# A change to a kernel

A Trainium2 kernel in raw Bass. Each change is traced through the code before it is run; then its result is given, and at the end why.

## The inputs

From the reference program:

~~~python
kernel_name = 'mk_gnn_preln_d4_gnn_r8_98f856'
~~~

The reference program's inputs, by name, type and shape:

~~~text
x: float32 [6250, 256]
src: int32 [100000]
dst: int32 [100000]
edge_type_11: int32 [100000]
L0_gnn_W_l: float32 [256, 256]
L0_gnn_W_r: float32 [256, 256]
L0_gnn_att: float32 [4, 64]
L0_gnn_bias: float32 [256]
L0_gnn_W1: float32 [256, 256]
L0_gnn_b1: float32 [256]
L0_gnn_W2: float32 [256, 256]
L0_gnn_b2: float32 [256]
L0_gnn_gamma1: float32 [256]
L0_gnn_beta1: float32 [256]
L0_gnn_gamma2: float32 [256]
L0_gnn_beta2: float32 [256]
L1_gnn_weight: float32 [256, 256]
L1_gnn_bias: float32 [256]
L1_gnn_alpha: float32 [11, 1]
L2_gnn_W1_msg: float32 [256, 256]
L2_gnn_b1_msg: float32 [256]
L2_gnn_W1_self: float32 [256, 256]
L2_gnn_b1_self: float32 [256]
L2_gnn_W2_msg: float32 [256, 256]
L2_gnn_b2_msg: float32 [256]
L2_gnn_W2_self: float32 [256, 256]
L2_gnn_b2_self: float32 [256]
L3_gnn_W_u: float32 [8, 256]
L3_gnn_b_u: float32 [8]
L3_gnn_W_v: float32 [8, 256]
~~~

## The kernel

This version passes the check below. Parts that the changes do not touch are left out, as marked.

~~~python
# ... lines 1 to 4 stand in the diff
F32 = mybir.dt.float32
I32 = mybir.dt.int32
BF16 = mybir.dt.bfloat16
ALU = mybir.AluOpType
ACT = mybir.ActivationFunctionType
AX = mybir.AxisListType
P = 128
N, D, E = (6250, 256, 100000)
NT = -(-N // P)
NP = NT * P
TAIL = N - (NT - 1) * P
ET = 784
EP = ET * P
PAIRS = ET // 2
NV = PAIRS + NT - 1
S = 2 * NV
SB = -(-S // P)
SP_ = SB * P
VP = SP_ // 2
VG = 4
NU = NV // VG
GS = 2 * VG
EG = 4
NEG = ET // EG
RG, RG0 = (6, 8)
EROWS = ET - (SB - 1) * P
HEADS0, HEADS3 = (4, 8)
WT = D + HEADS3
RELS = 11
LN_EPS = BN_EPS = 1e-05
BIG = 1e+30
GT = 7
ND = NP + P
RING = 4
CHAINS = 8
assert NV % VG == 0 and ET % 8 == 0 and NT == GT * GT and (TAIL > 0) and EROWS > 0
class Count:
    def __init__(self, sem):
        self.sem, self.base = (sem, 0)
class U:
    def __init__(self, val, c):
        self.val, self.c = (val, c)
class Turn:
    def __init__(self, val, c, total, inside):
        self.val, self.c, self.total, self.inside = val, c, total, inside
    def has(self, lag):
        return self.inside or 0 <= self.c - lag < self.total
    def at(self, lag):
        return U(self.val - lag, self.c - lag)
def turns(eng, total, body, lag, steady=None):
    first = -(-lag // body) * body
    loops = max(0, ((steady or total) - first) // body)
    if loops < 2:
        first, loops = total + lag, 0
    for v in range(first):
        yield Turn(v, v, total, False)
    if loops:
        with eng.Fori(0, loops) as i:
            for k in range(body):
                yield Turn(i * body + (first + k), first + k, total, True)
        for v in range(first + loops * body, total + lag):
            yield Turn(v, v, total, False)
def build(nc, t, out):
    with ExitStack() as top:
# ... lines 69 to 72 left out
        def sb(name, shape, dt=F32, ctx=top):
            return ctx.enter_context(nc.sbuf_tensor(own(name), shape, dt))
# ... lines 75 to 94 left out
        gidx = sb('gidx', [P, ET], I32)
        rel = sb('rel', [P, S])
        visits = sb('visits', [1, 5, VP], I32)
        node_of, pair_of, slot_of, group_of, slot0_of = (visits[0:1, k, :] for k in range(5))
        visits_by = sb('visits_by_group', [1, NEG], I32)
# ... lines 100 to 109 left out
        T0, T1, T2, T3 = (dram(f'table{i}', [NP, D]) for i in range(4))
        T4 = dram('table4', [NP, WT])
# ... lines 112 to 126 left out
        own_v, own_a, own_p = (sem(f's_own_{k}') for k in 'vap')
# ... lines 128 to 146 left out
        ring_free = [sem(f's_ring_free{b}') for b in range(RG0)]
# ... lines 148 to 150 left out
        def of_visits(eng, table, v0, regs, top):
            eng.load(regs, table[0:1, bass.ds(v0, len(regs))])
# ... lines 153 to 156 left out
        def at_tile(view, v):
            return view[:, bass.ds(v, 1), :].rearrange('p a c -> p (a c)')
# ... lines 159 to 169 left out
        with ExitStack() as ctx:
            pss = [bank(f'ps_m{i}', ctx) for i in range(2)]
            keys_i = part(A, 0, [ET]).bitcast(I32)
# ... lines 173 to 175 left out
            ers = sb('edge_rows_i', [P, SB, 3 * P], I32, ctx)
            ere = part(A, 2000, [SB, 2 * P]).bitcast(I32)
# ... lines 178 to 184 left out
            step_i = part(A, 9200, [SB]).bitcast(I32)
            et_i = part(A, 9300, [SB]).bitcast(I32)
# ... lines 187 to 193 left out
            with phase() as block:
                @block.sync
                def _(sp):
# ... lines 197 to 199 left out
                    sp.dma_start(ere[0:EROWS, SB - 1, :], t['edge_tiles'][(SB - 1) * P:ET, 0:2 * P]).then_inc(s_meta, 16)
# ... lines 201 to 225 left out
                def _(g):
                    g.memset(ident[:, :], 0.0).then_inc(own_p, 1)
                    g.wait_ge(own_p, 1)
                    g.sem_inc(own_p, -1)
# ... lines 230 to 233 left out
                    g.affine_select(out=ident[:, :], in_=ident[:, :], compare_op=ALU.not_equal, fill=1.0, base=0, pattern=[[-1, P]], channel_multiplier=1).then_inc(own_p, 1)
                    g.wait_ge(own_p, 1)
                    g.sem_inc(own_p, -1)
# ... lines 237 to 239 left out
                    top_edge = g.to_reg(ET - 1)
                    for c in range(SB):
                        g.indirect_dma_start(out=ers[:, c, :], out_offset=None, in_=t['edge_tiles'], in_offset=bass.IndirectOffsetOnAxis(ap=et_i[:, c:c + 1], axis=0), bounds_check=top_edge, oob_is_err=True).then_inc(s_tiles, 16)
# ... lines 243 to 245 left out
                def _(v):
# ... lines 247 to 301 left out
                    for c in range(SB):
                        n = min(P, ET - c * P)
                        v.wait_ge(tr_full[1], 1)
                        v.sem_inc(tr_full[1], -1)
                        v.tensor_copy(gidx[:, c * P:c * P + n], pss[1][:, 0:n])
# ... lines 307 to 311 left out
                    v.tensor_scalar(visits[0:1, 4, :], visits[0:1, 1, :], 2 * RG0 - 1, None, ALU.bitwise_and)
# ... lines 313 to 318 left out
                    v.scalar_tensor_tensor(out=visits[0:1, 2, :], in0=visits[0:1, 2, :], scalar=float(-2 * RG), in1=visits[0:1, 1, :], op0=ALU.mult, op1=ALU.add)
# ... lines 320 to 387 left out
        def ln_stats(view):
            with ExitStack() as ctx:
                st = sb('ln_parts', [P, NT, 6], F32, ctx)
                with phase() as block:
                    @block.vector
                    def _(v):
                        def stats(u):
                            v.bn_stats(st[:, bass.ds(u.val, 1), :].rearrange('p a c -> p (a c)'), at_tile(view, u.val))
# ... lines 396 to 431 left out
        def dense_loop(nsrc, ncols, wload, pre, post, mid_bias=False, nrows=0, save=None, beside=None, self_stages=(), gpsimd=None, prepare=None):
            with ExitStack() as ctx:
# ... lines 434 to 442 left out
                with phase() as block:
                    @block.sync
                    def _(sp):
# ... lines 446 to 450 left out
                        if save:
                            for g in range(GT):
                                sp.wait_ge(s_add.sem, 2 + (g + 1) * GT + s_add.base)
                                for table, view in save:
                                    sp.dma_start(table[g * GT * P:(g + 1) * GT * P, :].rearrange('(t p) c -> p t c', p=P), view[:, g * GT:(g + 1) * GT, :]).then_inc(s_st.sem, 16)
# ... lines 456 to 600 left out
        def ln_pre(view, keep=None):
            def pre(a, u, hs):
                scale, bias = (rstd[:, bass.ds(u.val, 1)], nmr[:, bass.ds(u.val, 1)])
# ... lines 604 to 611 left out
        def segment_softmax(LG, logits, heads, room, peak=None, beside=None, by_step=False):
# ... lines 613 to 624 left out
            with ExitStack() as ctx:
# ... lines 626 to 629 left out
                for h0 in range(0, heads, H):
                    mine = logits[:, :, h0:h0 + H]
                    with phase() as block:
# ... lines 633 to 698 left out
                        def _(v):
# ... lines 700 to 743 left out
                            for c in range(SB):
                                b = c % 2
                                full, free, from_ = (mid_full, src_free, psE) if by_step else (res_full, res_free, ps)
# ... lines 747 to 751 left out
                                v.sem_inc(free[b], 1)
# ... lines 753 to 878 left out
        def one_hot(v, hot, s):
            return v.tensor_scalar(hot, iota[:, :], rel[:, bass.ds(s, 1)], None, ALU.is_equal)
        def weighted_one_hot(v, hot, s, wgt):
            return v.tensor_scalar(hot, iota[:, :], rel[:, bass.ds(s, 1)], wgt[:, bass.ds(s, 1)], ALU.is_equal, ALU.mult)
        def rows_count(name, n=2):
            return [Count(sem(f's_rows_{name}{b}')) for b in range(n)]
        def add_visits(v, u, regs, acc, ps, width, nbank):
            nt = of_visits(v, node_of, u.val * VG, regs, NT - 1)
            for j in range(VG):
                v.wait_ge(step_full, 1)
                v.sem_inc(step_full, -1)
                v.wait_ge(s_add.sem, u.val * VG + (j + nbank) + s_add.base)
                dst_ = at_tile(acc, nt[j])
                v.tensor_tensor(dst_, dst_, ps[(u.c * VG + j) % nbank][:, 0:width], ALU.add).then_inc(s_add.sem, 1)
        def zero_acc(v, acc_flat, nbank):
            v.memset(acc_flat, 0.0).then_inc(own_v, 1)
            v.wait_ge(own_v, 1)
            v.sem_inc(own_v, -1)
            s_add_start(v, nbank)
        def s_add_start(v, nbank):
            v.sem_inc(s_add.sem, nbank)
        def landed_groups(sp, s_rows, used, unused, ring, keep=None, kept=None):
            behind = ring // 2
            def group(u):
                b = u.c % ring
                sp.wait_ge(s_rows[b].sem, (u.val - b) // ring * (16 * EG) + 16 * EG + s_rows[b].base)
                if keep:
                    keep(u, b)
                sp.sem_inc(s_landed.sem, 1)
            def release(u):
                b = u.c % ring
                done = sp.value_load(visits_by[0:1, bass.ds(u.val, 1)], min_val=1, max_val=NV)
                if kept:
                    kept(u, b)
                sp.wait_ge(used.sem, done + (used.base + unused))
                sp.sem_inc(ring_free[b], 1)
            for b in range(ring):
                sp.sem_inc(ring_free[b], 1)
            for t_ in turns(sp, NEG, ring, behind):
                if t_.has(0):
                    group(t_.at(0))
                if t_.has(behind):
                    release(t_.at(behind))
# ... lines 922 to 940 stand in the diff
                if fold:
                    parts = part(fold[1], 0, [2, CHAINS + 1, D])
                    total = part(fold[1], 2 * (CHAINS + 1) * D, [D])
                if own:
                    W = sb('own_weights', [P, 2, D], F32, ctx)
                    ownb = sb('own_bias', [P, D], F32, ctx)
                    h_tile = sb('own_tile', [P, D], F32, ctx)
                    hT = sb('own_T', [P, 2, P], F32, ctx)
                    psH = bank('ps_own_T', ctx)
                    psW = bank('ps_own', ctx)
                def beside(u):
                    return u.c % 2 == 0 and (not isinstance(u.val, int) or u.val // 2 < NT)
                with phase() as block:
                    @block.sync
                    def _(sp):
                        if weighted:
                            load(sp, wgt[:, :], wgt_d)
                        if fold:
                            for b in (0, 1):
                                load(sp, parts[:, b, CHAINS, :], bcast_row(fold[0]))
                        if own:
                            load(sp, W[:, :, :], kchunks(t[own[1]]))
                            load(sp, ownb[:, :], bcast_row(t[own[2]]))
                        if weighted or fold or own:
                            loaded(sp)
                            sp.sem_inc(aux_full[0], 1)
                            sp.sem_inc(aux_full[1], 1)
                        landed_groups(sp, s_rows, s_add, NB, RG)
                    @block.scalar
                    def _(a):
                        def sums_in(u):
                            b = u.c // 2 % 2
                            if beside(u):
                                a.wait_ge(src_free[b], 1)
                                a.sem_inc(src_free[b], -1)
                                a.dma_start(parts[:, b, 0:CHAINS, :], scat.rearrange('(k n) c -> n k c', k=CHAINS)[bass.ds(u.val * (P // 2), P), :, :]).then_inc(s_load[b].sem, 16)
                        def own_fill(u):
                            if beside(u):
                                a.activation(h_tile[:, :], at_tile(own[0], u.val // 2), ACT.Copy).then_inc(mid_full[0], 1)
                        def own_copyT(u):
                            if beside(u):
                                a.wait_ge(tr_full[0], 1)
                                a.sem_inc(tr_full[0], -1)
                                a.activation(hT[:, :, :].rearrange('p k n -> p (k n)'), psH[:, 0:2 * P], ACT.Copy).then_inc(lhs_full[0], 1)
                        if own:
                            for t_ in turns(a, NU, 2, 1, steady=2 * (NT - 1)):
                                if t_.has(0):
                                    own_fill(t_.at(0))
                                if t_.has(1):
                                    own_copyT(t_.at(1))
                        if fold:
                            for t_ in turns(a, 2 * NT, 4, 0):
# ... lines 993 to 999 stand in the diff
                        def multiply(u):
                            b = u.c % 2
                            slot = of_visits(te, slot_of, u.val * VG, slots, 2 * RG - 1)
                            group = of_visits(te, group_of, u.val * VG, groups, NEG)
                            te.wait_ge(hot_full[b], 1)
                            te.sem_inc(hot_full[b], -1)
                            for j in range(VG):
                                te.wait_ge(s_landed.sem, (group[j] & 255) + s_landed.base)
                                te.wait_ge(s_add.sem, u.val * VG + (j + 1) + s_add.base)
                                for k in (0, 1):
                                    x = te.matmul(ps[(u.c * VG + j) % NB][:, 0:width], hot[:, b, 2 * j + k, :], at_tile(G, slot[j] * 2 + k), start=k == 0, stop=k == 1)
                                x.then_inc(step_full, 1)
                        def own_trans(u):
                            if beside(u):
                                te.wait_ge(mid_full[0], 1)
                                te.sem_inc(mid_full[0], -1)
                                for k in (0, 1):
                                    x = te.transpose(psH[:, k * P:(k + 1) * P], h_tile[:, k * P:(k + 1) * P], ident[:, :])
                                x.then_inc(tr_full[0], 1)
                        def own_mm(u):
                            if beside(u):
                                te.wait_ge(lhs_full[0], 1)
                                te.sem_inc(lhs_full[0], -1)
                                for k in (0, 1):
                                    x = te.matmul(psW[:, 0:D], hT[:, k, :], W[:, k, :], start=k == 0, stop=k == 1)
                                x.then_inc(res_full[0], 1)
                        if own:
                            te.wait_ge(aux_full[1], 1)
                            te.sem_inc(aux_full[1], -1)
                            for t_ in turns(te, NU, 2, 0, steady=2 * (NT - 1)):
                                own_trans(t_.at(0))
                                multiply(t_.at(0))
                                own_mm(t_.at(0))
                        else:
                            if weighted:
                                te.wait_ge(aux_full[1], 1)
                                te.sem_inc(aux_full[1], -1)
                            for t_ in turns(te, NU, 2, 0):
                                multiply(t_.at(0))
                    @block.vector
                    def _(v):
                        regs = registers(v, f'nt_{name}', VG)
                        if width > D:
                            v.memset(G[:, :, D:width], 1.0).then_inc(own_v, 1)
# ... lines 1044 to 1052 left out
                        def hots(u):
                            b = u.c % 2
                            if weighted:
                                for j in range(GS):
                                    x = weighted_one_hot(v, hot[:, b, j, :], u.val * GS + j, wgt)
                            else:
                                for j in range(GS):
                                    x = one_hot(v, hot[:, b, j, :], u.val * GS + j)
# ... lines 1061 to 1083 left out
                        if fold:
                            for b in (0, 1):
                                v.sem_inc(src_free[b], 1)
                            for t_ in turns(v, NU, 4, 1, steady=2 * (NT - 1)):
                                if t_.has(0):
                                    hots(t_.at(0))
                                if t_.has(0):
                                    fold_sum(t_.at(0))
                                if t_.has(1):
                                    adds(t_.at(1))
                                if t_.has(0):
                                    fold_add(t_.at(0))
                            for b in (0, 1):
                                v.wait_ge(src_free[b], 1)
                                v.sem_inc(src_free[b], -1)
                        elif own:
                            for t_ in turns(v, NU, 2, 1, steady=2 * (NT - 1)):
                                if t_.has(0):
                                    hots(t_.at(0))
                                if t_.has(1):
                                    adds(t_.at(1))
                                if t_.has(1):
                                    own_out(t_.at(1))
                        else:
                            for t_ in turns(v, NU, 2, 1):
                                if t_.has(0):
                                    hots(t_.at(0))
                                if t_.has(1):
                                    adds(t_.at(1))
            s_add.base += NV + NB
            s_landed.base += NEG
            for b in range(RG):
                s_rows[b].base += 16 * EG * len(range(b, NEG, RG))
            if fold:
                for b in (0, 1):
                    s_load[b].base += 16 * len(range(b, NT, 2))
        def attention_fetch0(LG, attc, room):
            G = part(room, 0, [RG0 * EG, D])
            rows_by = part(room, RG0 * EG * D, [2, GS * P // 2]).bitcast(BF16)
            spread = part(room, RG0 * EG * D + GS * P, [2, GS * P])
            s_rows = rows_count('att0_', RG0)
            s_keep = [Count(sem(f's_keep{b}')) for b in range(RG0)]
# ... lines 1126 to 1131 stand in the diff
                psF = [bank(f'psF{b}', ctx) for b in (0, 1)]
                psL = [bank(f'psL{b}', ctx) for b in (0, 1)]
                with phase() as block:
                    @block.sync
                    def _(sp):
                        sp.wait_ge(ping, 1)
                        sp.sem_inc(ping, -1)
                        for h in range(HEADS0):
                            load(sp, attc[h % 2 * 64:h % 2 * 64 + 64, h // 2, h:h + 1], t['L0_gnn_att'][h:h + 1, :].rearrange('a c -> c a'), allow_slow_non_contiguous=True)
                        loaded(sp)
                        sp.sem_inc(pong, 1)
                        def keep(u, b):
                            sp.dma_start(Eb[bass.ds(u.val * 2, 2), :, :].rearrange('a p c -> p a c'), G[:, b * EG:(b + 1) * EG, :].rearrange('p (a k) c -> p a (k c)', k=2)).then_inc(s_keep[b].sem, 16)
                        def kept(u, b):
                            sp.wait_ge(s_keep[b].sem, (u.val - b) // RG0 * 16 + 16 + s_keep[b].base)
# ... lines 1147 to 1153 stand in the diff
                            if u.c % VG:
                                return
                            b = u.c // VG % 2
                            a.wait_ge(row_free[b], 1)
                            a.sem_inc(row_free[b], -1)
                            a.dma_start(rows_by[:, b, :], rrow_d[bass.ds(u.val * 2, GS), :].rearrange('(a q) e -> a (q e)', a=1).partition_broadcast(P).rearrange('p a e -> p (a e)')).then_inc(s_row_in[b], 16)
                        def copyF(u):
                            b = u.c % 2
                            a.wait_ge(mid_full[b], 1)
                            a.sem_inc(mid_full[b], -1)
                            a.activation(featT[:, b].rearrange('p k n -> p (k n)'), psF[b][:, :], ACT.Copy).then_inc(act_full[b], 1)
                        for t_ in turns(a, NV, 2 * VG, 9):
                            if t_.has(0):
                                rows_in(t_.at(0))
                            if t_.has(9):
                                copyF(t_.at(9))
                    @block.tensor
                    def _(te):
                        regs = registers(te, 'nt_att0', VG)
                        def fetch_xr(u):
                            b, ub = (u.c % 2, u.c // VG % 2)
                            if u.c % VG == 0:
                                te.wait_ge(hot_ready[ub], 1)
                                te.sem_inc(hot_ready[ub], -1)
                            nt = te.snap(regs[u.c % VG], min_val=0, max_val=NT - 1)
                            for k in (0, 1):
                                at = (u.c % VG * 2 + k) * P
                                x = te.matmul(psX[b][:, k * D:(k + 1) * D], spread[:, ub, at:at + P], at_tile(A256, nt), start=True, stop=True)
                            x.then_inc(res_full[b], 1)
                        def load_nt(u):
                            if u.c % VG == 0:
                                te.load(regs, node_of[0:1, bass.ds(u.val, VG)])
                        def transF(u):
                            b = u.c % 2
                            te.wait_ge(src_full[b], 1)
                            te.sem_inc(src_full[b], -1)
                            for k in range(4):
                                x = te.transpose(psF[b][:, k * P:(k + 1) * P], feat[:, b, k * P:(k + 1) * P], ident[:, :])
                            x.then_inc(mid_full[b], 1)
                        def logit(u):
                            b, gb = (u.c % 2, u.c // VG % 2)
                            te.wait_ge(act_full[b], 1)
                            te.sem_inc(act_full[b], -1)
# ... lines 1197 to 1217 left out
                    def _(v):
# ... lines 1219 to 1240 left out
                        def feats(u):
                            b = u.c % 2
                            if u.c % VG == 0:
                                v.load(slots, slot0_of[0:1, bass.ds(u.val, VG)])
                                v.load(groups, group_of[0:1, bass.ds(u.val, VG)])
                            slot = v.snap(slots[u.c % VG], min_val=0, max_val=2 * RG0 - 1)
# ... lines 1247 to 1250 left out
                            v.tensor_tensor(feat[:, b, :], G[:, bass.ds(slot * 2, 2), :].rearrange('p a c -> p (a c)'), psX[b][:, :], ALU.add).then_inc(own_v, 1)
# ... lines 1252 to 1257 left out
                        def logits_out(u):
# ... lines 1259 to 1263 left out
                            v.tensor_copy(LG[:, bass.ds((u.val - (VG - 1)) * 2, GS), :], psL[gb][:, 0:GS * HEADS0].rearrange('p (s h) -> p s h', h=HEADS0)).then_inc(aux_free[gb], 1)
# ... lines 1265 to 1281 left out
        def attention_sum(name, LG, heads, head_major, extras, acc, acc_flat, room):
# ... lines 1283 to 1286 left out
            Gs = part(room, LB * GS * D, [2 * GS, width])
            hot = part(room, LB * GS * D + 2 * GS * width, [2, GS, P])
            s_back_in = [sem(f's_back_in_{name}{b}') for b in range(LB)]
            back_free = [sem(f's_back_free_{name}{b}') for b in range(LB)]
            with ExitStack() as ctx:
                minus = sb('minus_rel', [P, S], F32, ctx)
                ps = [bank(f'ps_p{i}', ctx) for i in range(NB)]
                with phase() as block:
                    @block.sync
                    def _(sp):
                        pairs = registers(sp, f'pair_in_{name}', VG)
                        def back(u):
# ... lines 1299 to 1302 left out
                            for j in range(VG):
                                sp.dma_start(GL[:, b, j, :], Eb[bass.ds(pair[j], 1), :, :].rearrange('a p c -> p (a c)')).then_inc(s_back_in[b], 16)
# ... lines 1305 to 1307 left out
                    def _(a):
                        pairs = registers(a, f'pair_more_{name}', VG)
                        def more(u):
# ... lines 1311 to 1314 left out
                            for j in range(GS):
                                x = a.activation(hot[:, b, j, :], iota[:, :], ACT.Square, bias=minus[:, bass.ds(u.val * GS + j, 1)])
# ... lines 1317 to 1320 left out
                            for j in range(VG):
                                at = D
                                for table, k in [(LG, heads)] + extras:
                                    x = a.activation(Gs[:, b * GS + 2 * j:b * GS + 2 * j + 2, at:at + k], table[:, bass.ds(pair[j] * 2, 2), :], ACT.Copy)
# ... lines 1325 to 1329 left out
                    def _(te):
                        def multiply(u):
# ... lines 1332 to 1336 left out
                            for j in range(VG):
# ... lines 1338 to 1342 left out
                                for k in (0, 1):
                                    x = te.matmul(ps[(u.c * VG + j) % NB][:, 0:width], hot[:, b, 2 * j + k, :], Gs[:, b * GS + 2 * j + k, :], start=k == 0, stop=k == 1)
# ... lines 1345 to 1348 left out
                    def _(v):
# ... lines 1350 to 1359 left out
                        def scale(u):
# ... lines 1361 to 1364 left out
                            for j in range(VG):
                                w = LG[:, bass.ds(pair[j] * 2, 2), :]
                                out_ = Gs[:, b * GS + 2 * j:b * GS + 2 * j + 2, 0:D]
# ... lines 1368 to 1391 left out
        def grp(view, u, n=GT):
            return view[:, bass.ds(u.val * n, n), :]
        def column_norm(Y, gamma, beta, finish, scale_, gb, beside=None):
            with ExitStack() as ctx:
# ... lines 1396 to 1400 left out
                with phase() as block:
# ... lines 1402 to 1410 left out
                    def _(g):
                        g.memset(ones[:, 0, :], 1.0).then_inc(own_p, 1)
                        g.wait_ge(own_p, 1)
                        g.sem_inc(own_p, -1)
                        g.affine_select(out=ones[:, 1, :], in_=ones[:, 0, :], compare_op=ALU.is_ge, fill=0.0, base=TAIL - 1, pattern=[[0, P]], channel_multiplier=-1).then_inc(own_p, 1)
                        g.wait_ge(own_p, 1)
                        g.sem_inc(own_p, -1)
# ... lines 1418 to 1514 left out
        def scatter_pass(SUP, room, table):
            Q = 4
            NQ = S // Q
            RB = 4
# ... lines 1519 to 1528 left out
            with ExitStack() as ctx:
# ... lines 1530 to 1533 left out
                idx = sb('idx', [P, RB, Q], I32, ctx)
# ... lines 1535 to 1538 left out
                with phase() as block:
                    @block.sync
                    def _(sp):
# ... lines 1542 to 1545 left out
                        for g in range(GT):
                            sp.dma_start(table[g * GT * P:(g + 1) * GT * P, :].rearrange('(t p) c -> p t c', p=P), SUP[:, g * GT:(g + 1) * GT, :]).then_inc(s_st.sem, 16)
                            s_st.base += 16
                        def rows_in(u):
# ... lines 1550 to 1552 left out
                            sp.dma_start(srow[:, b * Q:(b + 1) * Q, :].rearrange('p q e -> p (q e)'), srcrow_d[bass.ds(u.val * Q, Q), :].rearrange('(a q) e -> a (q e)', a=1).partition_broadcast(P).rearrange('p a e -> p (a e)')).then_inc(s_load[b].sem, 16)
# ... lines 1554 to 1557 left out
                    def _(g):
                        g.memset(lower, 1.0).then_inc(own_p, 1)
                        g.wait_ge(own_p, 1)
                        g.sem_inc(own_p, -1)
                        g.iota(dump_row[:, :], [[0, 1]], base=NP, channel_multiplier=1, allow_small_or_imprecise_dtypes=True)
                        g.iota(start[:, :], [[ND, CHAINS]], base=0, channel_multiplier=0, allow_small_or_imprecise_dtypes=True)
                        g.affine_select(out=lower, in_=lower, compare_op=ALU.is_gt, fill=0.0, base=0, pattern=[[-1, P]], channel_multiplier=1).then_inc(own_p, 1)
                        g.wait_ge(own_p, 1)
                        g.sem_inc(own_p, -1)
# ... lines 1567 to 1570 left out
                        def scatter(u):
                            b, half = (u.c % RB, u.c % 2)
# ... lines 1573 to 1576 left out
                            for j in range(Q):
                                k = half * Q + j
                                if not isinstance(u.val, int) or u.val >= 2:
                                    g.wait_ge(s_scat[k].sem, (u.val - half) * (16 // 2) + s_scat[k].base)
                                g.reg_add(bound, nought, CHAINS * ND - 1)
                                g.indirect_dma_start(out=scat, out_offset=bass.IndirectOffsetOnAxis(ap=idx[:, b, j:j + 1], axis=0), in_=sums[:, b, j, :], in_offset=None, bounds_check=bound, oob_is_err=True, compute_op=ALU.add).then_inc(s_scat[k].sem, 16)
                        def landed(u):
                            b, half = (u.c % RB, u.c % 2)
                            if isinstance(u.val, int) and u.val >= NQ - 2:
                                for k in range(half * Q, half * Q + Q):
# ... lines 1587 to 1668 left out
                    def _(v):
# ... lines 1670 to 1672 left out
                        v.sem_inc(aux_full[1], -1)
                        v.tensor_tensor(row.rearrange('p (n k) -> p n k', k=CHAINS), source.rearrange('p (n k) -> p n k', k=CHAINS), start[:, :].unsqueeze(1).to_broadcast([P, S // CHAINS, CHAINS]), ALU.add)
                        v.tensor_scalar(away, source, -1.0, dump_row[:, 0:1], ALU.mult, ALU.add).then_inc(own_v, 1)
                        v.wait_ge(own_v, 1)
                        v.sem_inc(own_v, -1)
                        def marks(u):
                            b, rb = (u.c % 2, u.c % RB)
                            v.wait_ge(hot_free[b], 1)
                            v.sem_inc(hot_free[b], -1)
                            src = [source[:, bass.ds(u.val * Q + j, 1)] for j in range(Q)]
                            steps = bass.ds(u.val * Q, Q)
                            for j in range(Q):
                                weighted_one_hot(v, hot[:, b * Q + j, :], u.val * Q + j, wgt)
                            v.wait_ge(s_load[b].sem, (u.val - b) * (16 // 2) + 16 + s_load[b].base)
                            for j in range(Q):
                                x = v.scalar_tensor_tensor(out=marked[:, j, :], in0=srow[:, b * Q + j, :], scalar=src[j], in1=lower, op0=ALU.is_equal, op1=ALU.mult, accum_out=earlier[:, b, j:j + 1])
                            x.then_inc(own_v, 1)
                            for j in range(Q):
                                x = v.tensor_scalar(same[:, b * Q + j, :], srow[:, b * Q + j, :], src[j], None, ALU.is_equal)
                            x.then_inc(hot_full[b], 1)
                            v.wait_ge(own_v, 1)
                            v.sem_inc(own_v, -1)
                            v.scalar_tensor_tensor(out=earlier[:, b, :], in0=earlier[:, b, :], scalar=0.0, in1=away[:, steps], op0=ALU.is_gt, op1=ALU.mult).then_inc(own_v, 1)
                            v.wait_ge(own_v, 1)
                            v.sem_inc(own_v, -1)
                            v.wait_ge(slot_kept[rb], 1)
                            v.sem_inc(slot_kept[rb], -1)
                            v.tensor_tensor(idx[:, rb, :], earlier[:, b, :], row[:, steps], ALU.add).then_inc(idx_full[rb], 1)
                        for t_ in turns(v, NQ, RB, 0):
                            marks(t_.at(0))
            for b in (0, 1):
                s_load[b].base += 16 * NQ // 2
        def attention_fetch3(LG, SV, rows_room, T_room):
            R3 = 6
            NG3 = ET // GS
            AHEAD = 13
            G = part(rows_room, 0, [R3 * GS, WT])
            rows_by = part(T_room, 0, [2, GS * P // 2]).bitcast(BF16)
            spread = part(T_room, 2 * GS * P, [2, GS * P])
            s_rows = rows_count('att3_', R3)
            s_row_in = [sem(f's_row_in3{b}') for b in (0, 1)]
            row_free = [sem(f's_row_free3{b}') for b in (0, 1)]
            kept3 = [Count(sem(f's_kept3{b}')) for b in range(R3)]
# ... lines 1716 to 1721 stand in the diff
                    def _(sp):
                        def keep(u):
                            b = u.c % R3
                            sp.wait_ge(s_rows[b].sem, (u.val - b) // R3 * (16 * GS) + 16 * GS + s_rows[b].base)
                            for j in range(VG):
                                sp.dma_start(Eb[bass.ds(u.val * VG + j, 1), :, :].rearrange('a p (s c) -> p (a s) c', c=D), G[:, b * GS + 2 * j:b * GS + 2 * j + 2, 0:D]).then_inc(kept3[b].sem, 16)
                        def release(u):
                            b = u.c % R3
                            sp.wait_ge(kept3[b].sem, (u.val - b) // R3 * (16 * VG) + 16 * VG + kept3[b].base)
                            sp.wait_ge(read3[b], 1)
                            sp.sem_inc(read3[b], -1)
                            sp.sem_inc(free3[b], 1)
                        for b in range(R3):
                            sp.sem_inc(free3[b], 1)
                        behind = R3 // 2
                        for t_ in turns(sp, NG3, R3, behind):
                            if t_.has(0):
                                keep(t_.at(0))
                            if t_.has(behind):
                                release(t_.at(behind))
                        for b in range(R3):
                            sp.wait_ge(free3[b], 1)
# ... lines 1744 to 1750 stand in the diff
                            b = u.c % 2
                            a.wait_ge(row_free[b], 1)
                            a.sem_inc(row_free[b], -1)
                            a.dma_start(rows_by[:, b, :], rrow_d[bass.ds(u.val * GS, GS), :].rearrange('(a q) e -> a (q e)', a=1).partition_broadcast(P).rearrange('p a e -> p (a e)')).then_inc(s_row_in[b], 16)
                        for t_ in turns(a, NU, 2, 0):
                            rows_in(t_.at(0))
                    @block.tensor
                    def _(te):
                        regs = registers(te, 'nt_att3', VG)
                        def scores(u):
                            b = u.c % 2
                            nt = of_visits(te, node_of, u.val * VG, regs, NT - 1)
                            te.wait_ge(hot_full[b], 1)
                            te.sem_inc(hot_full[b], -1)
                            te.wait_ge(res_free[b], 1)
                            te.sem_inc(res_free[b], -1)
                            for j in range(GS):
                                x = te.matmul(psS[b][:, j * HEADS3:(j + 1) * HEADS3], spread[:, b, j * P:(j + 1) * P], at_tile(SV, nt[j // 2]), start=True, stop=True)
                            x.then_inc(res_full[b], 1)
                        for t_ in turns(te, NU, 2, 0):
                            scores(t_.at(0))
                    @block.vector
                    def _(v):
                        pairs = registers(v, 'pair_att3', VG)
                        v.memset(LG[:, :, :], 0.0).then_inc(own_v, 1)
                        v.wait_ge(own_v, 1)
                        v.sem_inc(own_v, -1)
                        for b in (0, 1):
                            v.sem_inc(res_free[b], 1)
                            v.sem_inc(row_free[b], 1)
                        def hots(u):
                            b = u.c % 2
                            v.wait_ge(s_row_in[b], 16)
                            v.sem_inc(s_row_in[b], -16)
                            v.tensor_scalar(spread[:, b, :], rows_by[:, b, :], lane_no[:, 0:1], None, ALU.is_equal).then_inc(hot_full[b], 1)
                        def scores_in(u):
                            b = u.c % 2
                            pair = of_visits(v, pair_of, u.val * VG, pairs, PAIRS - 1)
                            v.wait_ge(res_full[b], 1)
                            v.sem_inc(res_full[b], -1)
                            v.sem_inc(row_free[b], 1)
                            for j in range(VG):
                                x = LG[:, bass.ds(pair[j] * 2, 2), :]
# ... lines 1794 to 1797 left out
                        def logits(u):
                            gb = u.c % R3
                            x = LG[:, bass.ds(u.val * GS, GS), :]
                            v.wait_ge(s_rows[gb].sem, (u.val - gb) // R3 * (16 * GS) + 16 * GS + s_rows[gb].base)
                            v.tensor_tensor(x, x, G[:, gb * GS:(gb + 1) * GS, D:WT], ALU.add).then_inc(own_v, 1)
# ... lines 1803 to 1811 left out
                        steady = (NU - first) // R3 * R3
                        with v.Fori(0, steady // R3) as i:
                            for k in range(R3):
                                hots(U(i * R3 + (first + k), first + k))
                                scores_in(U(i * R3 + (first + k - 1), first + k - 1))
                                logits(U(i * R3 + k, k))
# ... lines 1818 to 1840 left out
        with ExitStack() as ctx:
# ... lines 1842 to 1866 left out
            dense_loop(1, 2 * D, w0, ln_pre(B256, H0), post0, nrows=2, save=[(T0, XL)], beside=lambda a: zero_sums(a, range(0, 3)), self_stages=(self_leak, self_sum, self_logit), gpsimd=self_weigh)
        with ExitStack() as L0:
# ... lines 1869 to 1876 left out
            with ExitStack() as ctx:
                xl = part(A, 0, [GT, D])
                sm = [sb(f'small{k}', [P, GT, HEADS0], F32, ctx) for k in range(4)]
                with phase() as block:
                    @block.sync
                    def _(sp):
                        def group(u):
                            sp.wait_ge(src_free[0], 1)
                            sp.sem_inc(src_free[0], -1)
                            sp.dma_start(xl[:, :, :], T0[bass.ds(u.val * (GT * P), GT * P), :].rearrange('(t p) c -> p t c', p=P)).then_inc(s_load[0].sem, 16)
# ... lines 1887 to 1901 left out
                    def _(v):
                        v.sem_inc(src_free[0], 1)
                        def join(u):
                            acc = ACCB[:, bass.ds(u.val * GT, GT), :]
                            wsum, peak, hit = (acc[:, :, D:D + 4], acc[:, :, D + 4:D + 8], acc[:, :, D + 8:D + 9])
                            e, s_, x2, x3 = (k[:, :, :] for k in sm)
                            sl = SL[:, bass.ds(u.val * GT, GT), :]
# ... lines 1909 to 1946 left out
                            wide = [P, GT, HEADS0, D // HEADS0]
                            rows_ = acc[:, :, 0:D]
                            v.tensor_tensor(heads_of(rows_), heads_of(rows_), e.unsqueeze(3).to_broadcast(wide), ALU.mult).then_inc(own_v, 1)
# ... lines 1950 to 1952 left out
                            v.tensor_tensor(heads_of(xl[:, :, :]), heads_of(xl[:, :, :]), s_.unsqueeze(3).to_broadcast(wide), ALU.mult).then_inc(own_v, 1)
# ... lines 1954 to 1997 left out
        dense_loop(1, D, w_ffn, copy_pre, post_ffn, mid_bias=True, nrows=1, prepare=(norm_mult, norm_shift))
# ... lines 1999 to 2018 left out
        with phase() as block:
            @block.scalar
            def _(a):
                def norm(u):
                    x = a.activation(at_tile(A256, u.val), at_tile(B256, u.val), ACT.Relu, bias=nmr[:, bass.ds(u.val, 1)], scale=rstd[:, bass.ds(u.val, 1)])
# ... lines 2024 to 2043 left out
        def sums_pre(acc):
            def pre(a, u, hs):
                return a.activation(hs[:, 0, :], acc[:, bass.ds(u.val, 1), 0:D].rearrange('p a c -> p (a c)'), ACT.Copy)
            return pre
        def post_conv1(v, u, ps, rows):
            y = at_tile(A256, u.val)
            dg = ACC1[:, bass.ds(u.val, 1), D:D + 1].rearrange('p a c -> p (a c)')
            v.tensor_copy(deg[:, bass.ds(u.val, 1)], dg)
# ... lines 2052 to 2058 left out
        dense_loop(1, D, conv_weights(1), sums_pre(ACC1), post_conv1, nrows=1, save=[(T3, A256)])
        plain_pass('l2b', T3, C256, C[:, 0:NT * D], D, False, own=(A256, 'L2_gnn_W2_self', 'L2_gnn_b2_self'))
        def post_conv2(v, u, ps, rows):
# ... lines 2062 to 2065 left out
            v.scalar_tensor_tensor(out=x, in0=rows[:, 0, :], scalar=deg[:, bass.ds(u.val, 1)], in1=x, op0=ALU.mult, op1=ALU.add).then_inc(own_v, 1)
# ... lines 2067 to 2069 left out
        dense_loop(1, D, conv_weights(2), sums_pre(C256), post_conv2, nrows=1)
        ln_stats(B256)
        H4 = tiles(A, WT)
        with ExitStack() as L3:
# ... lines 2074 to 2078 left out
            def pre_uv(a, u, hs):
                scale, bias = (rstd[:, bass.ds(u.val, 1)], nmr[:, bass.ds(u.val, 1)])
                a.activation(H4[:, bass.ds(u.val, 1), 0:D].rearrange('p a c -> p (a c)'), at_tile(B256, u.val), ACT.Relu, bias=bias, scale=scale)
                return a.activation(hs[:, 0, :], at_tile(B256, u.val), ACT.Relu, bias=bias, scale=scale)
            def post_uv(v, u, ps, rows):
                v.tensor_tensor(H4[:, bass.ds(u.val, 1), D:WT].rearrange('p a c -> p (a c)'), ps[:, 0:HEADS3], rows[:, 0, 0:HEADS3], ALU.add)
                return v.tensor_copy(at_tile(SV, u.val), ps[:, HEADS3:2 * HEADS3])
            dense_loop(1, 2 * HEADS3, w_uv, pre_uv, post_uv, nrows=1, save=[(T4, H4)])
# ... lines 2087 to 2090 left out
            with ExitStack() as ctx:
                rd = sb('denominators', [P, GT, HEADS3], F32, ctx)
                with phase() as block:
                    @block.vector
                    def _(v):
                        def final(u):
                            acc = ACC3[:, bass.ds(u.val * GT, GT), :]
# ... lines 2098 to 2131 left out
def kernel(**inputs):
    import concourse.bacc as bacc
    from concourse.bass_utils import run_bass_kernel_spmd as run
# ... lines 2135 to 2143 left out
    dst = np.pad(np.asarray(inputs["dst"]), (0, pad), constant_values=N).reshape(ET, P)
    src = np.pad(np.asarray(inputs["src"]), (0, pad)).reshape(ET, P)
    typ = np.pad(np.asarray(inputs["edge_type_11"]), (0, pad), constant_values=RELS).reshape(ET, P)
    give("edge_tiles", np.concatenate([dst, src, typ], axis=1))
    give("dst_last", dst[:, P - 1])
    give("W_uv", np.concatenate([np.asarray(inputs["L3_gnn_W_u"]).T, np.asarray(inputs["L3_gnn_W_v"]).T], axis=1))
# ... lines 2150 to 2153 left out
~~~

## The check

Each version is built for the chip and then run in the instruction-level simulator with its race detector on. The run must end, and the outputs must be finite and agree with the reference within bounds. A version can fail by a data race, a semaphore race, a deadlock, NaN or inf, wrong values, a read of memory that it has not written, or a refusal by the build. The simulator fills memory that was never written with NaN and refuses most reads of bytes that still belong to an earlier tile.

## Change 1, to the kernel above

~~~diff
--- before.py
+++ after.py
@@ -1,4 +1,5 @@
 from contextlib import ExitStack
+import math
 import numpy as np
 import concourse.bass as bass
 from concourse import mybir
@@ -922,19 +923,35 @@
             for b in range(ring):
                 sp.wait_ge(ring_free[b], 1)
                 sp.sem_inc(ring_free[b], -1)
-        def gather(g, table, rows_of, s_rows, ring, per, free):
-            for n in range(ET // per):
-                b = n % ring
-                g.wait_ge(free[b], 1)
-                g.sem_inc(free[b], -1)
-                for j in range(per):
-                    column = n * per + j
-                    g.indirect_dma_start(out=rows_of(b * per + j), out_offset=None, in_=table, in_offset=bass.IndirectOffsetOnAxis(ap=gidx[:, column:column + 1], axis=0)).then_inc(s_rows[b].sem, 16)
+        def gather(g, table, rows_of, s_rows, ring, per, free, idx):
+            wide = 2 * per
+            steps = ET // wide
+            def bring(u):
+                at = u.c % 2 * wide
+                g.tensor_copy(idx[:, at:at + wide], gidx[:, bass.ds(u.val * wide, wide)]).then_inc(own_p, 1)
+            def fetch(u):
+                at = u.c % 2 * wide
+                for half in (0, 1):
+                    b = (2 * u.c + half) % ring
+                    g.wait_ge(free[b], 1)
+                    g.sem_inc(free[b], -1)
+                    for j in range(per):
+                        column = at + half * per + j
+                        g.indirect_dma_start(out=rows_of(b * per + j), out_offset=None, in_=table, in_offset=bass.IndirectOffsetOnAxis(ap=idx[:, column:column + 1], axis=0)).then_inc(s_rows[b].sem, 16)
+            for t_ in turns(g, steps, math.lcm(2, ring // 2), 1):
+                if t_.has(1):
+                    g.wait_ge(own_p, 1)
+                    g.sem_inc(own_p, -1)
+                if t_.has(0):
+                    bring(t_.at(0))
+                if t_.has(1):
+                    fetch(t_.at(1))
         def plain_pass(name, table, acc, acc_flat, width, weighted, fold=None, own=None):
             NB = 4
             s_rows = rows_count(name, RG)
             with ExitStack() as ctx:
                 G = sb('rows_in', [P, RG * EG, width], F32, ctx)
+                idx = sb('gather_rows', [P, 4 * EG], I32, ctx)
                 hot = sb('hot', [P, 2, GS, P], F32, ctx)
                 wgt = sb('step_weights', [P, S], F32, ctx) if weighted else None
                 ps = [bank(f'ps_p{i}', ctx) for i in range(NB)]
@@ -993,7 +1010,7 @@
                                 sums_in(t_.at(0))
                     @block.gpsimd
                     def _(g):
-                        gather(g, table, lambda k: G[:, k, 0:D], s_rows, RG, EG, ring_free)
+                        gather(g, table, lambda k: G[:, k, 0:D], s_rows, RG, EG, ring_free, idx)
                     @block.tensor
                     def _(te):
                         slots, groups = registers(te, f'slot_{name}', VG), registers(te, f'group_{name}', VG)
@@ -1126,6 +1143,7 @@
             s_row_in = [sem(f's_row_in{b}') for b in (0, 1)]
             row_free = [sem(f's_row_free{b}') for b in (0, 1)]
             with ExitStack() as ctx:
+                idx = sb('gather_rows', [P, 4 * EG], I32, ctx)
                 feat = sb('feat', [P, 2, 2 * D], F32, ctx)
                 featT = sb('featT', [P, 2, 4, P], F32, ctx)
                 psX = [bank(f'psX{b}', ctx) for b in (0, 1)]
@@ -1147,7 +1165,7 @@
                         landed_groups(sp, s_rows, s_used, 0, RG0, keep, kept)
                     @block.gpsimd
                     def _(g):
-                        gather(g, T0, lambda k: G[:, k, :], s_rows, RG0, EG, ring_free)
+                        gather(g, T0, lambda k: G[:, k, :], s_rows, RG0, EG, ring_free, idx)
                     @block.scalar
                     def _(a):
                         def rows_in(u):
@@ -1716,6 +1734,7 @@
             free3 = [sem(f's_slot_free3{b}') for b in range(R3)]
             read3 = [sem(f's_slot_read3{b}') for b in range(R3)]
             with ExitStack() as ctx:
+                idx = sb('gather_rows', [P, 4 * GS], I32, ctx)
                 psS = [bank(f'psS{b}', ctx) for b in (0, 1)]
                 with phase() as block:
                     @block.sync
@@ -1744,7 +1763,7 @@
                             sp.sem_inc(free3[b], -1)
                     @block.gpsimd
                     def _(g):
-                        gather(g, T4, lambda k: G[:, k, :], s_rows, R3, GS, free3)
+                        gather(g, T4, lambda k: G[:, k, :], s_rows, R3, GS, free3, idx)
                     @block.scalar
                     def _(a):
                         def rows_in(u):
~~~

### Trace

1. The diff by hunk.
 - Imports: `import math`, used in `math.lcm`.
 - `gather`: new parameter `idx`; `bring` copies a block of `gidx` into one half of `idx` on GpSimd with an increment of `own_p`; `fetch` issues the indirect DMAs from `idx`; `turns` drives both with lag 1.
 - `plain_pass`: new `idx` [P, 16] I32, and the call.
 - `attention_fetch0`: the same buffer of 16 columns, and the call with ring `RG0` = 8.
 - `attention_fetch3`: `idx` [P, 32] I32, and the call with `R3` = 6, `GS` = 8, `free3`.

2. Shapes. In `plain_pass` and `attention_fetch0`, `wide` = 8 and `steps` = 784/8 = 98 exactly. In `attention_fetch3`, `wide` = 16 and `steps` = 49 exactly. The halves start at columns 0 and `wide`; the last column is 15 in a width of 16, or 31 in a width of 32. The last `bring` reads `gidx` columns 776..783 or 768..783. All lie inside. Growth is 64 or 128 bytes per partition, so no space total is formed.

3. Do slots survive the loop's static indices? For ring 6 the body is lcm(2,3) = 6, `first` = 6, and `loops` = (98-6)//6 = 15. The loop covers v = 6..95, then the tail yields 96, 97, 98. One trip advances 12 groups, which is 0 mod 6, and six blocks, which is 0 mod 2. For ring 8 the body is 4, `first` = 4, `loops` = 23; the loop covers 4..95, and one trip moves 8 groups and 4 blocks. For `free3`, `first` = 6, `loops` = 7; the loop covers 6..47, and the tail is 48, 49. In a middle turn, v = 7 at ring 6, `fetch` has c = 6, so the slots are 12 % 6 = 0 and 1 and the half is 0. Real groups 12 and 13 use slots 0 and 1 as before. The mapping is unchanged.

4. Are the row semaphores still matched? Each group still gives 4 (or 8) increments of 16 on `s_rows[b]`, in group order; `landed_groups` waits `(u.val - b) // ring * (16 * EG) + 16 * EG`. At group 12, b = 0, that is 2*64+64 = 192, the third group on slot 0. The totals for `base` are unchanged. Closed.

5. `own_p`. At v = 0 only `bring(0)` runs, and the semaphore reaches 1. At v = 1 the wait on 1 passes, it is decremented to 0, `bring(1)` raises it to 1 on completion, and `fetch(0)` runs. At v = 98 there is a wait, a decrement and `fetch(97)`; the semaphore ends at 0. Only one increment is ever outstanding, so the wait can only be met by the intended `bring`. The visible earlier uses on GpSimd also end with a decrement. The count is sound.

6. Is the copied index there before a DMA reads it? `fetch(t-1)` is issued after the wait for `bring(t-1)`. The Trainium skill, on the GPSIMD engine, says that a wait on the producer's semaphore is what covers partitions written by another core. That wait is present, so read-after-write closes. The `gidx` source is filled by `v.tensor_copy(gidx[:, c * P:c * P + n], ...)` in an earlier phase, and the old gather read the same tensor. SBUF to SBUF I32 is a legal GpSimd `tensor_copy`; edge source numbers are far below 2^24.

7. Deadlock question. `bring` needs no slot, and `fetch` takes `free[b]` in the old order. At v = 1 it takes groups 0 and 1, at v = 2 groups 2 and 3, at v = 3 groups 4 and 5, on the initial credits of `ring_free`. At v = 4 it needs group 0's release, which rests on consumers that do not depend on later gathers beyond what they did before. Nothing new blocks.

8. The reverse hazard: is a half of `idx` finished being read when it is overwritten? `bring(2)` runs at v = 2 and writes columns 0..7. Those columns are the offset operands of `fetch(0)`'s eight DMAs, issued at v = 1. Between them stands only
`g.wait_ge(own_p, 1)` / `g.sem_inc(own_p, -1)`,
which at v = 2 waits for `bring(1)`. `bring(1)` was issued before `fetch(0)`, so its completion says nothing of those DMAs. Their completion goes to `s_rows[0]` and `s_rows[1]`, which GpSimd never waits on here.

9. Could `free[b]` order it indirectly? At v = 4 `fetch(3)` waits for slot 0's release, meaning group 0 landed. But `bring(4)` runs before `fetch(3)` and overwrites half 0, read by `fetch(2)`, groups 4 and 5. The credits gained before `bring(4)` are the initial ones only. In the middle, at v = 50, `bring(50)` overwrites what `fetch(48)`, groups 96 and 97, reads; the last `fetch` before it took credits for 96 and 97, which prove groups 90 and 91 landed. With ring 8 and with `free3` the gap is also at least one ring. The landing of the very groups concerned is never waited for.

10. Does queue order close it? The Trainium skill's GPSIMD page says consecutive Pool instructions are no barrier between the Q7 cores: a core starts the next instruction when its own share is done. Its DMA page says descriptors come from a pair of Q7 cores. So cores 2..7 can overwrite their partitions of `idx` while that pair still takes offsets from all 128 partitions for the last DMAs of `fetch(t-2)`. Issue order therefore does not order this write after that read. The old gather had no such write: `gidx` stayed constant through the phase.

11. In contrast `scatter_pass` guards its own index ring: `v.wait_ge(slot_kept[rb], 1)` stands before `idx[:, rb, :]` is written. Its increment is in lines left out, so that supports no more than that an index buffer needs a return signal. The new `idx` has none.

12. Weighing. Space, indices, counts and progress hold. The unguarded overwrite of `idx` recurs from the third block on, in every pass using `gather`, beginning with `bring(2)` against `fetch(0)`. Its detection turns on whether the detector holds the offset operand as read until the DMA completes or only until its issue; if the latter, the version passes. The forecast is a data race on `idx`, with real doubt on that point.

Verdict before the run: it fails with a data race (chance of passing: 42 in 100).

### Result

The version failed with a data race.

~~~text
RaceCondition: Single-core race (core 0)
WRITE(gather_rows) without proper synchronization with prior op READ(gather_rows) that updates s_rows_att0_0 to 16, but this WRITE only waited on s_rows_att0_0 >= 0.
Prior Instruction I-2114 :  PL DMACopy out=[dt.float32@regionB_set:[[12985, 128], [1, 256]]] in=[dt.float32@table0_set:[[256, 6272], [1, 256]], dt.int32@gather_rows_set:[[16, 128], [1, 1]], R[Pool_last_index_2112]] queue=qPoolDynamic mode=Copy oob_is_err=True cce_op=AluOpType.bypass single_packet=False ant_dge_precooked=False  update:S[s_rows_att0_0]+=16
Current Instruction I-2140 :  PL TensorCopy out=[dt.int32@gather_rows_set:[[16, 128], [1, 8]]] in=[dt.int32@gidx_set+16:[[784, 128], [1, 8]]]  update:S[s_own_p]++1
~~~

## Trying a fix

Steps 8 and 9 found it: I-2140 is `bring(2)`, writing `gather_rows` columns 0..7; I-2114 belongs to `fetch(0)`, whose `s_rows_att0_0` count the write never awaited. A deeper index ring lets the existing `free[b]` credits prove those reads finished, in all passes.

~~~diff
--- before.py
+++ after.py
@@ -928,8 +928,8 @@
             steps = ET // wide
             def bring(u):
-                at = u.c % 2 * wide
+                at = u.c % ring * wide
                 g.tensor_copy(idx[:, at:at + wide], gidx[:, bass.ds(u.val * wide, wide)]).then_inc(own_p, 1)
             def fetch(u):
-                at = u.c % 2 * wide
+                at = u.c % ring * wide
                 for half in (0, 1):
                     b = (2 * u.c + half) % ring
@@ -939,5 +939,5 @@
                         column = at + half * per + j
                         g.indirect_dma_start(out=rows_of(b * per + j), out_offset=None, in_=table, in_offset=bass.IndirectOffsetOnAxis(ap=idx[:, column:column + 1], axis=0)).then_inc(s_rows[b].sem, 16)
-            for t_ in turns(g, steps, math.lcm(2, ring // 2), 1):
+            for t_ in turns(g, steps, ring, 1):
                 if t_.has(1):
                     g.wait_ge(own_p, 1)
@@ -952,5 +952,5 @@
             with ExitStack() as ctx:
                 G = sb('rows_in', [P, RG * EG, width], F32, ctx)
-                idx = sb('gather_rows', [P, 4 * EG], I32, ctx)
+                idx = sb('gather_rows', [P, 2 * RG * EG], I32, ctx)
                 hot = sb('hot', [P, 2, GS, P], F32, ctx)
                 wgt = sb('step_weights', [P, S], F32, ctx) if weighted else None
@@ -1144,5 +1144,5 @@
             row_free = [sem(f's_row_free{b}') for b in (0, 1)]
             with ExitStack() as ctx:
-                idx = sb('gather_rows', [P, 4 * EG], I32, ctx)
+                idx = sb('gather_rows', [P, 2 * RG0 * EG], I32, ctx)
                 feat = sb('feat', [P, 2, 2 * D], F32, ctx)
                 featT = sb('featT', [P, 2, 4, P], F32, ctx)
@@ -1735,5 +1735,5 @@
             read3 = [sem(f's_slot_read3{b}') for b in range(R3)]
             with ExitStack() as ctx:
-                idx = sb('gather_rows', [P, 4 * GS], I32, ctx)
+                idx = sb('gather_rows', [P, 2 * R3 * GS], I32, ctx)
                 psS = [bank(f'psS{b}', ctx) for b in (0, 1)]
                 with phase() as block:
~~~

With ring 8, `bring(8)` overwrites the block of `fetch(0)`; `fetch(4)` has already taken the slot 0 and 1 credits that follow the landing of groups 0 and 1. Rings of 6 close likewise, and `free3` follows `s_rows` through `keep`. Each loop trip moves whole rings. The buffers take 192, 256 and 384 bytes per partition, up to 256 more than before; the unseen space total is the main risk, and a small one. Chance of passing: 88 in 100.

The patched version passed the check.

The pass confirms that the larger `idx` ring removes the reported race and fits in SBUF; the patched version was not run on a chip. It cures the fault: a rewrite now follows slot credits that SP gives only after the rows landed. It gives up up to 256 bytes more per partition and, for ring 8, a loop body of eight turns in place of four. `import math` is left unused. The run tested no buffer's hunk alone.

## Why change 1 failed

The deciding rule comes from the message: the offset operand of an indirect DMA counts as read until that DMA's completion is proven. Before the change the offsets stood in `gidx`, which nothing rewrote during the phase.

Chip: the Trainium skill's GPSIMD page lets a Q7 core start the next instruction while others still work, and its DMA page gives descriptor building to a pair of cores. Harm is therefore possible, not settled.

The trace in hindsight. Steps 8 and 9 decided it and hold, as does step 12's choice of the first pair. Step 10's "still takes offsets from all 128 partitions" is an inference about when the descriptor cores read the offsets, which the run does not test. Step 12's doubt is settled: the detector holds the offset operand as read until the DMA's completion, not merely until its issue. The patched version shows that the `free` credits, too late for two blocks, are early enough for `ring` blocks.

To carry over. When indirect DMAs start taking offsets from a small rotating buffer, check that each rewrite follows a wait which proves that the DMAs that read the block have completed. A wait on the previous copy, or issue order on the same Pool queue, does not prove it.
